# A change to a kernel

A Trainium2 kernel in raw Bass. Each change is traced through the code before it is run; then its result is given, and at the end why.

## The inputs

From the reference program:

~~~python
kernel_name = 'mk_gnn_preln_d4_gnn_r32_b95f37'
~~~

The reference program's inputs, by name, type and shape:

~~~text
x: float32 [3125, 256]
src: int32 [50000]
dst: int32 [50000]
edge_type_16: int32 [50000]
L0_gnn_W1: float32 [256, 256]
L0_gnn_b1: float32 [256]
L0_gnn_W2: float32 [256, 256]
L0_gnn_b2: float32 [256]
L0_gnn_a: float32 [1]
L1_gnn_relvectors: float32 [16, 256]
L1_gnn_w_ih: float32 [768, 256]
L1_gnn_w_hh: float32 [768, 256]
L1_gnn_b_ih: float32 [768]
L1_gnn_b_hh: float32 [768]
L2_gnn_W: float32 [256, 256]
L2_gnn_b: float32 [256]
L2_gnn_gamma: float32 [256]
L2_gnn_beta: float32 [256]
L3_gnn_weight: float32 [256, 256]
L3_gnn_attn_l: float32 [4, 64]
L3_gnn_attn_r: float32 [4, 64]
~~~

## The kernel

This version passes the check below. Parts that the changes do not touch are left out, as marked.

~~~python
import math
from collections import namedtuple
from contextlib import ExitStack
import concourse.bass as bass
from concourse import mybir
F32, BF16, F16 = mybir.dt.float32, mybir.dt.bfloat16, mybir.dt.float16
F8, I32, U32, U16 = mybir.dt.float8e4, mybir.dt.int32, mybir.dt.uint32, mybir.dt.uint16
ALU = mybir.AluOpType
ACT = mybir.ActivationFunctionType
AX = mybir.AxisListType
NODES, EDGES, FEAT, RELS, HEADS = 3125, 50000, 256, 16, 4
P = 125
TILES = NODES // P
CHUNKS = EDGES // P
PITCH = 128
ROW = TILES * PITCH
WORDS = PITCH // 4
WIN = 25
WPT = P // WIN
WINDOWS = NODES // WIN
KEYS = TILES * WIN
HALF_A = 13
QUAD, BULK = 4, 8
KW = 640
RELW = 160
HALVES = 314
EVEN, ODD = float(0x38), float(0x3800)
SLOT = 128
BATCH = 5
def capacities():
    out = []
    for n in range(WINDOWS):
        share = math.sqrt((n + 1) / WINDOWS) - math.sqrt(n / WINDOWS)
        mean = EDGES * share
        out.append(math.ceil((mean + 5 * math.sqrt(mean * (1 - share))) / SLOT))
    return out
CAP = capacities()
FIRST = [sum(CAP[:n]) for n in range(WINDOWS + 1)]
SLOTS = FIRST[WINDOWS]
GROUPS = -(-SLOTS // SLOT)
PADDED = EDGES + (max(CAP) + 1) * SLOT
# ... lines 42 to 74 left out
        self.eng, self.sem, self.per_tile, self.n = eng, sem, per_tile, 0
# ... lines 76 to 79 left out
    def link(self, ins):
        self.n += 1
        assert self.n <= self.per_tile
        ins.then_inc(self.sem, 1)
        self.eng.wait_ge(self.sem, self.base + self.n)
        return self
class Kernel:
    def __init__(self, nc, ctx, d):
# ... lines 88 to 93 left out
        self.adj_all = sb("adj", [128, TILES, ROW], F8)
        self.adj = self.adj_all[0:P, :, :]
# ... lines 96 to 163 left out
        quads = [self.big[:, QUAD * KW * n:QUAD * KW * (n + 1)] for n in range(2)] + [flat8[:, 0:QUAD * KW]]
        self.key_half, self.key_byte = (self.big[:, 2 * QUAD * KW + 4 * GROUPS * SLOT * n:2 * QUAD * KW + 4 * GROUPS * SLOT * (n + 1)]
                                        .bitcast(F32) for n in range(2))
        self.hot_keys = [q.rearrange("p (u n) -> p u n", u=QUAD) for q in quads]
# ... lines 168 to 170 left out
        at = 4 * QUAD * KW
        self.iota_keys = self.big[:, at:at + 2 * KW].bitcast(F16)
        self.iota_lo = self.big[:, at + 2 * KW:at + 2 * KW + 512].bitcast(F32)
        at = 4 * FEAT
        self.key_hi = self.work[:, at:at + GROUPS * SLOT]
        at += GROUPS * SLOT
        self.key_low = self.work[:, at:at + 3 * GROUPS * SLOT // 2].bitcast(F16).rearrange("p (k s) -> p k s", k=3)
        at += 3 * GROUPS * SLOT // 2
# ... lines 179 to 182 left out
    def sem(self, name):
        self.phase_sems.append(self.nc.alloc_semaphore(name=name))
        return self.phase_sems[-1]
# ... lines 186 to 197 left out
def edge_sums(k, name, x, key, other, value, outdegree=False):
# ... lines 199 to 209 left out
    with nc.Block() as block:
# ... lines 211 to 245 left out
        def _(dve):
            def run(general):
# ... lines 248 to 251 left out
                with dve.Fori(0, TILES) as i:
                    with dve.Fori(0, CHUNKS // DEEP) as h:
                        for slot in range(DEEP):
# ... lines 255 to 258 left out
                            v.tensor_scalar(oh[slot], iota[:, 0:P], keyf[slot], offset[:, bass.ds(i, 1)],
                                            ALU.subtract, ALU.is_equal).then_inc(hot, 1)
# ... lines 261 to 310 left out
def main(k, built):
# ... lines 312 to 316 left out
    slots = k.big[0:P, :].rearrange("p (t j c) -> p t j c", t=4, c=PITCH)
    cols = k.adj.rearrange("p j (t c) -> p j t c", c=PITCH)
# ... lines 319 to 339 left out
    D = sems("deg_", "plus_one root pads")
# ... lines 341 to 347 left out
    G = sems("gru_", "acc copied turned turned_out product rz read gates pre new x var rstd nmr h hi lo diagonal")
    hold_in = [k.sem(f"gru_hold{n}") for n in range(len(hold))]
    x_in = k.sems("cell_x_in")
    C = sems("gcn_", "acc copied product read var rstd x var2 rstd2 nmr2 h turned turned_out product_z z left")
# ... lines 352 to 357 left out
    flat = k.adj[:, :, :].rearrange("p t c -> p (t c)")
# ... lines 359 to 371 left out
    def sync(sp):
# ... lines 373 to 413 left out
        sp.wait_ge(built["used"], SLOTS)
# ... lines 415 to 462 left out
    def gpsimd(pool):
# ... lines 464 to 477 left out
        pool.wait_ge(built["used"], SLOTS)
        g.memset(slots[:, :, :, P:PITCH], 0.0).then_inc(D["pads"], 1)
        pool.wait_ge(D["plus_one"], 1)
        g.tensor_tensor(k.dinv[:, 0:TILES], k.dinv[:, 0:TILES], k.mhalf[:, 0:TILES], ALU.pow).then_inc(D["root"], 1)
# ... lines 482 to 495 left out
    def tensor(pe):
        def flip(f):
# ... lines 498 to 503 left out
            for j in range(j0, j1):
                last = pe.matmul(k.ps[0:P, f % 4, (j - j0) * P:(j - j0 + 1) * P], k.adj[:, i, PITCH * j:PITCH * j + P],
# ... lines 506 to 539 left out
        def mean2(i, j0, j1):
            if j0 == 0 and i >= 4:
                pe.wait_ge(M["t"], i - 3)
            for j in range(j0, j1):
                if i == 0 and j in (0, EARLY):
                    pe.wait_ge(A["lo"], EARLY if j == 0 else TILES)
                last = pe.matmul(k.ps[0:P, i % 4, :], k.adj[:, j, PITCH * i:PITCH * i + P], k.pairA[:, j, :],
# ... lines 547 to 581 left out
        def turn_hold(p):
# ... lines 583 to 590 left out
            last.then_inc(G["turned"], 1)
# ... lines 592 to 628 left out
        def turn_h(i):
# ... lines 630 to 635 left out
            last.then_inc(C["turned"], 1)
# ... lines 637 to 716 left out
        for n in range(BATCH):
# ... lines 718 to 720 left out
    def scalar(act):
# ... lines 722 to 773 left out
        def turned_out(p):
            act.wait_ge(G["turned"], p + 1)
# ... lines 776 to 799 left out
        def norm_x(i):
            act.wait_ge(C["nmr2"], i + 1)
            if i >= 2:
                act.wait_ge(C["turned"], i - 1)
            s.activation(k.ho[i % 2][:, :], k.x3[:, i, :], ACT.Relu, bias=k.st2[i % 2][:, 10:11],
                         scale=k.st2[i % 2][:, 9:10]).then_inc(C["h"], 1)
        def turned_h_out(i):
            act.wait_ge(C["turned"], i + 1)
# ... lines 808 to 886 left out
    def vector(dve):
        v = nc.vector
        stt = v.scalar_tensor_tensor
        own = Chain(dve, k.sem("main_own"), 100000).tile(0)
# ... lines 891 to 938 left out
        def overlay(i):
            own.link(v.tensor_tensor(k.over, k.over, k.adj[:, i, :].bitcast(U32), ALU.bitwise_or))
# ... lines 941 to 954 left out
        def low_m(i):
            dve.wait_ge(M["hi"], i + 1)
            v.tensor_tensor(k.pairB[:, i, FEAT:2 * FEAT], k.t[i % 2], k.pairB[:, i, 0:FEAT], ALU.subtract).then_inc(M["lo"], 1)
# ... lines 958 to 979 left out
        def low_h(i):
            dve.wait_ge(B["hi"], i + 1)
            stt(out=k.pairA[:, i, FEAT:2 * FEAT], in0=k.ho[i % 2][:, :], scalar=UP, in1=k.pairA[:, i, 0:FEAT],
                op0=ALU.mult, op1=ALU.subtract).then_inc(B["lo"], 1)
        def biases(i):
# ... lines 985 to 989 left out
            stt(out=k.adj[:, i, PITCH * i:PITCH * i + P], in0=k.ident[:, 0:P], scalar=1.0 / CNT, in1=k.adj[:, i, PITCH * i:PITCH * i + P],
# ... lines 991 to 1034 left out
        dve.wait_ge(D["root"], 1)
# ... lines 1036 to 1057 left out
                low_g(2 * p - 1)
            if p + 1 < NP:
                scale(p + 1)
        own.link(v.tensor_scalar(k.rsD4[:, 0:TILES], k.rsD[:, 0:TILES], UP / CNT, k.gunscale[:, :], ALU.mult, ALU.mult))
        after_g(TILES - 1)
        low_g(TILES - 1)
        dve.wait_ge(built["padded"], 1)
        dve.wait_ge(A["lo"], TILES)
        own.link(v.memset(k.over, 0))
        for i in range(TILES):
            overlay(i)
            combine(i)
            low_m(i)
            if i == 0:
                source_keys()
        ballot()
        skip_bias(0)
        for i in range(TILES):
            after_x(i)
            if i + 1 < TILES:
                skip_bias(i + 1)
            low_h(i)
        for i in range(TILES):
            biases(i)
            if i >= 1:
                cell(i - 1)
            reset(i)
            if i >= 1:
                low_s(i - 1)
        cell(TILES - 1)
        low_s(TILES - 1)
        for i in range(TILES):
            norm_c(i)
        for n, (t0, t1) in enumerate(SPREAD):
            dve.wait_ge(T["spread"], n + 1)
            v.tensor_scalar(equal[:, t0:t1, :], k.ps[0:P, 1 + n % 3, 0:P * (t1 - t0)].rearrange("p (t e) -> p t e", e=P), k.index[0:P, :],
                            None, ALU.is_equal).then_inc(T["equal"], 1)
        dve.wait_ge(T["numbers"], 1)
        here = mask.rearrange("p (e t) -> p e t", t=TILES)
        own.link(v.tensor_tensor(here, k.number[:, 0:TILES].unsqueeze(1).to_broadcast([P, TILES, TILES]),
                                   k.src_key[:, 0, :].unsqueeze(2).to_broadcast([P, TILES, TILES]), ALU.is_equal))
        for n in range(BATCH):
            tiles = slice(5 * n, 5 * n + 5)
            dve.wait_ge(T["found"], n + 1)
            own.link(v.tensor_tensor(picked.rearrange("p (e t h) -> p e t h", e=5, h=HEADS),
                                       k.ps[0:P, 1 + n, 0:500].rearrange("p (e t h) -> p e t h", e=5, h=HEADS),
                                       here[:, tiles, :].unsqueeze(3).to_broadcast([P, 5, TILES, HEADS]), ALU.mult))
            own.link(v.tensor_reduce(al[:, tiles, :], picked.rearrange("p (e t h) -> p e h t", e=5, h=HEADS), AX.X, ALU.add))
        verdict()
        for n, (t0, t1) in enumerate(PART):
            PT = t1 - t0
            a, f, x = al[:, t0:t1, :], far[:, t0:t1, :], k.x3[:, t0:t1, :]
            most = k.st[0][:, 0:PT]
            dve.wait_ge(gathered[n], 16 * PT)
            own.link(v.tensor_tensor(a, a, f[:, :, FEAT:FEAT + HEADS], ALU.add))
            own.link(stt(out=a, in0=a, scalar=0.01, in1=a, op0=ALU.mult, op1=ALU.max))
            own.link(v.tensor_reduce(most, a, AX.X, ALU.max))
            v.tensor_tensor(a, a, most.unsqueeze(2).to_broadcast([P, PT, HEADS]), ALU.subtract).then_inc(T["shifted"], 1)
            dve.wait_ge(T["raised"], n + 1)
            own.link(v.tensor_reduce(most, a, AX.X, ALU.add))
            own.link(v.reciprocal(most, most))
            own.link(v.tensor_tensor(a, a, most.unsqueeze(2).to_broadcast([P, PT, HEADS]), ALU.mult))
            own.link(v.tensor_tensor(near[:, 0:FEAT * PT].rearrange("p (t h c) -> p t h c", h=HEADS, c=DH),
                                       f[:, :, 0:FEAT].rearrange("p t (h c) -> p t h c", h=HEADS),
                                       a.unsqueeze(3).to_broadcast([P, PT, HEADS, DH]), ALU.mult))
            sums = total[:, 0:DH * PT].rearrange("p (t c) -> p t c", c=DH)
            own.link(v.tensor_reduce(sums, near[:, 0:FEAT * PT].rearrange("p (t h c) -> p t c h", h=HEADS, c=DH), AX.X, ALU.add))
            v.tensor_tensor(x.rearrange("p t (h c) -> p t h c", h=HEADS), x.rearrange("p t (h c) -> p t h c", h=HEADS),
                            sums.unsqueeze(2).to_broadcast([P, PT, HEADS, DH]), ALU.add).then_inc(T["done"], 1)
    return Stage(sync, gpsimd, vector, scalar, tensor)
def build(k):
    nc, d = k.nc, k.d
    last_in, row_in = k.sem("build_last_in"), nc.alloc_semaphore(name="build_row_in")
    x_in = [k.sem(f"build_x{n}") for n in range(BATCH)]
    small_in, rel_in, h_out = k.sem("build_small_in"), k.sem("build_rel_in"), k.sem("build_h_out")
    iotas, runs, padded = k.sem("build_iotas"), k.sem("build_runs"), k.sem("build_padded")
    first_known, start_known, placed, indexed = (k.sem("build_" + n) for n in ("first", "start", "placed", "indexed"))
    edges_in = [nc.alloc_semaphore(name=f"build_edges{g}") for g in range(GROUPS)]
    keyed, turned, key_out = k.sem("build_keyed"), k.sem("build_turned"), k.sem("build_key_out")
    var, rstd, nmr = k.sem("build_var"), k.sem("build_rstd"), k.sem("build_nmr")
# ... lines 1138 to 1143 stand in the diff
    def area(n, width):
        return temp[:, n * SG:n * SG + width]
    raw = temp[:, 0:3 * SG].bitcast(I32).rearrange("p (g e k) -> p g e k", g=GROUPS, k=3)
    raw_rows = temp[:, 0:3 * SG].bitcast(I32).rearrange("p (g n) -> p g n", g=GROUPS)
    tile, lo_key, rel_key, din, hi_key = (area(3 + n, SG).rearrange("p (g e) -> p g e", e=SLOT) for n in range(5))
    win_of, chosen, mark = area(8, SG), area(9, SG), area(10, SG)
    ends, near = area(11, CHUNKS).bitcast(I32), area(12, P).bitcast(I32)
    col = area(13, 64)
    pidx, thresh, count, count_i, near_count, before, at2 = (col[:, n:n + 1] for n in (0, 1, 2, 3, 4, 5, 6))
    rhs = col[:, 8:10]
    slot_at, slot_f, slot_i = col[:, 10:10 + GROUPS], col[:, 20:20 + GROUPS], col[:, 30:30 + GROUPS].bitcast(I32)
    where = col[:, 40:40 + 2 * GROUPS].rearrange("p (g k) -> p g k", k=2)
    stats = k.ln[:, 0:6 * TILES].rearrange("p (t k) -> p t k", k=6)
    moments = k.ln[:, 6 * TILES:8 * TILES].rearrange("p (t k) -> p t k", k=2)
    neg_mean, spread, dev, shift = (k.ln[:, n * TILES:(n + 1) * TILES] for n in (8, 9, 10, 11))
    per = TILES // BATCH
    def sync(sp):
        sp.dma_start(ends[0:P, :], d["dstT"][P - 1:P, :].rearrange("o c -> (o c)").partition_broadcast(P)).then_inc(last_in, 16)
        for n in range(BATCH):
            sp.dma_start(k.xall[:, per * n:per * (n + 1), :], d["x"][:, per * n:per * (n + 1), :]).then_inc(x_in[n], 16)
        sp.dma_start(k.rel[:, :], d["relv"][:, :]).then_inc(rel_in, 16)
        for n in range(BATCH):
            sp.wait_ge(h_ready, per * (n + 1))
            settle(sp, k)
            sp.dma_start(d["h0p"][:, per * n:per * (n + 1), :], k.xall[:, per * n:per * (n + 1), :]).then_inc(h_out, 16)
        sp.wait_ge(h_out, 16 * BATCH)
        sp.wait_ge(small_in, 48)
        sp.wait_ge(rel_in, 16)
    def gpsimd(pool):
        g = nc.gpsimd
        def iota(out, pattern, base, step):
            return g.iota(out, pattern=pattern, base=base, channel_multiplier=step, allow_small_or_imprecise_dtypes=True)
        def root(n):
            part = slice(per * n, per * (n + 1))
            pool.wait_ge(var, n + 1)
            g.tensor_tensor(dev[:, part], spread[:, part], k.mhalf[:, part], ALU.pow).then_inc(rstd, 1)
            pool.wait_ge(rstd, n + 1)
            g.tensor_tensor(shift[:, part], neg_mean[:, part], dev[:, part], ALU.mult).then_inc(nmr, 1)
        def gather(n):
            g.indirect_dma_start(raw_rows[:, n, :], None, d["edges"],
                                 bass.IndirectOffsetOnAxis(ap=slot_i[:, n:n + 1], axis=0)).then_inc(edges_in[n], 16)
        iota(thresh, [[0, 1]], 0, WIN)
        iota(pidx, [[0, 1]], 0, 1)
        iota(k.iota_lo, [[1, 128]], 0, 0).then_inc(iotas, 1)
        g.memset(k.mhalf[:, :], -0.5)
        n = 0
        while n < WINDOWS:
            same = 1
            while n + same < WINDOWS and CAP[n + same] == CAP[n]:
                same += 1
            iota(win_of[:, FIRST[n]:FIRST[n + same]], [[1, same], [0, CAP[n]]], n, 0)
            n += same
        g.memset(win_of[:, SLOTS:SG], float(2 * WINDOWS))
        iota(slot_at, [[SLOT * SLOT, GROUPS]], 0, SLOT).then_inc(runs, 1)
        pool.wait_ge(first_known, 1)
        g.indirect_dma_start(near[0:P, :], None, d["dst_rows"],
                             bass.IndirectOffsetOnAxis(ap=count_i[0:P, :].bitcast(I32), axis=0)).then_inc(row_in, 16)
        iota(k.iota_keys, [[1, KW]], 0, 0)
        g.memset(k.ones[:, :], 1.0).then_inc(runs, 1)
        root(0)
        pool.wait_ge(indexed, 1)
        for n in range(GROUPS):
# ... lines 1206 to 1219 stand in the diff
        own = Chain(dve, ok, 1000).tile(0)
        def count_of(out, x, y, width):
            return v.tensor_scalar(mark[0:P, 0:width], x, y, 0.0, ALU.is_lt, ALU.add, accum_out=out)
        def moments_of(n):
            dve.wait_ge(x_in[n], 16)
            part = slice(per * n, per * (n + 1))
            for i in range(per * n, per * (n + 1)):
                last = v.bn_stats(stats[:, i, :], k.xall[:, i, :])
            own.link(last)
            for i in range(per * n, per * (n + 1)):
                last = v.bn_aggr(moments[:, i, :], stats[:, i, :])
            own.link(last)
            v.tensor_scalar(neg_mean[:, part], moments[:, part, 0], -1.0, None, ALU.mult)
            v.tensor_scalar(spread[:, part], moments[:, part, 1], EPS, 1.0 / UP ** 2, ALU.add, ALU.mult).then_inc(var, 1)
        def keys(a, b):
            for n in range(a, b):
                dve.wait_ge(edges_in[n], 16)
            g = slice(a, b)
            src, dst, rel = (raw[:, g, :, n] for n in range(3))
            base = where[:, g, 1:2].to_broadcast([128, b - a, SLOT])
            v.tensor_copy(rel_key[:, g, :], rel)
            own.link(v.tensor_tensor(din[:, g, :], dst, base, ALU.subtract))
            own.link(v.tensor_scalar(tile[:, g, :], src, 0.5, 1.0 / P, ALU.add, ALU.mult))
            own.link(v.tensor_scalar(tile[:, g, :], tile[:, g, :], -0.5, None, ALU.add))
            own.link(v.tensor_scalar(tile[:, g, :], tile[:, g, :], 12582912.0, None, ALU.add))
            own.link(v.tensor_scalar(tile[:, g, :], tile[:, g, :], -12582912.0, None, ALU.add))
            stt(out=lo_key[:, g, :], in0=tile[:, g, :], scalar=-float(P), in1=src, op0=ALU.mult, op1=ALU.add)
            stt(out=hi_key[:, g, :], in0=din[:, g, :], scalar=float(TILES), in1=tile[:, g, :], op0=ALU.mult,
                op1=ALU.add).then_inc(keyed, b - a)
        def magnitudes():
            scratch, mag = k.st[1], k.work[:, 0:2 * FEAT].rearrange("f (c n) -> f c n", c=KC)
            absb = k.t[0]
            dve.wait_ge(small_in, 48)
            dve.wait_ge(runs, 2)
            stt(out=mag, in0=k.W1[:, :, :], scalar=-1.0, in1=k.W1[:, :, :], op0=ALU.mult, op1=ALU.max).then_inc(abs_ready, 1)
            stt(out=absb, in0=k.b1[:, :], scalar=-1.0, in1=k.b1[:, :], op0=ALU.mult, op1=ALU.max)
            own.link(stt(out=scratch[:, 1:2], in0=k.slope[:, :], scalar=-1.0, in1=k.slope[:, :], op0=ALU.mult, op1=ALU.max))
            own.link(v.tensor_scalar(scratch[:, 1:2], scratch[:, 1:2], 1.0, None, ALU.max))
        def scales():
            scratch, absb = k.st[1], k.t[0]
            dve.wait_ge(bound, 1)
            own.link(stt(out=absb, in0=k.ps[0:P, 5, 0:FEAT], scalar=16.0, in1=absb, op0=ALU.mult, op1=ALU.add))
            own.link(v.tensor_reduce(scratch[:, 0:1], absb, AX.X, ALU.max))
            own.link(v.tensor_scalar(scratch[:, 0:1], scratch[:, 0:1], scratch[:, 1:2], None, ALU.mult))
            own.link(v.tensor_scalar(scratch[:, 0:1], scratch[:, 0:1], 2.0 ** -60, None, ALU.max))
            own.link(v.tensor_scalar(scratch[:, 2:3].bitcast(I32), scratch[:, 0:1].bitcast(I32), 0x7F800000, None,
                                     ALU.bitwise_and))
            own.link(v.tensor_scalar(scratch[:, 3:4], scratch[:, 2:3], 2.0 ** -14, None, ALU.mult))
            own.link(v.reciprocal(k.gscale[:, :], scratch[:, 3:4]))
            v.tensor_scalar(k.gunscale[:, :], scratch[:, 3:4], CNT, None, ALU.mult)
            own.link(v.tensor_tensor(k.gslope[:, :], k.gscale[:, :], k.slope[:, :], ALU.mult))
        def halves(a, b):
            dve.wait_ge(key_out, b)
            part = slice(SLOT * a, SLOT * b)
            hi, half, byte = k.key_hi[:, part], k.key_half[:, part], k.key_byte[:, part]
            own.link(v.tensor_scalar(half, hi, 0.5, -0.25, ALU.mult, ALU.add))
# ... lines 1276 to 1282 stand in the diff
            part = slice(BULK * m, BULK * (m + 1))
            v.tensor_tensor(k.hot_lo[m % 2], k.iota_keys[:, 0:128].unsqueeze(1).to_broadcast([128, BULK, 128]),
                            k.key_low[:, 0, part].unsqueeze(2).to_broadcast([128, BULK, 128]), ALU.is_equal)
            v.tensor_tensor(k.hot_rel[m % 2].rearrange("p u (a b) -> p u a b", b=32)[:, :, 0:5:4, 0:WIN],
                            k.iota_keys[:, 0:WIN].unsqueeze(1).unsqueeze(1).to_broadcast([128, BULK, 2, WIN]),
                            k.key_low[:, 1:3, part].rearrange("p k u -> p u k").unsqueeze(3).to_broadcast([128, BULK, 2, WIN]),
                            ALU.is_equal)
# ... lines 1290 to 1296 stand in the diff
            last.then_inc(hot, 1)
        def inverse_degree(i):
            dve.wait_ge(deg_in, i + 1)
            v.tensor_copy(k.indeg[:, i:i + 1], k.ps[0:P, 4 + i % 2, 256:257])
            own.link(v.tensor_scalar(k.rsB[:, i:i + 1], k.ps[0:P, 4 + i % 2, 256:257], 1.0, 1.0 / CNT, ALU.max, ALU.mult))
            v.reciprocal(k.rsB[:, i:i + 1], k.rsB[:, i:i + 1]).then_inc(deg_out, 1)
        def combine(i):
            dve.wait_ge(aw_out, i + 1)
            wait_past(dve, lo, i - 1)
            stt(out=k.t[i % 2], in0=k.ps[0:P, 6 + i % 2, FEAT:2 * FEAT], scalar=k.rsB[:, i:i + 1], in1=k.aw[i % 2],
                op0=ALU.mult, op1=ALU.add).then_inc(t_ready, 1)
        v.memset(k.rel_area.bitcast(U32), 0)
        v.memset(k.odeg8[:, :], 0.0)
        dve.wait_ge(iotas, 1)
        own.link(v.tensor_scalar(k.ident_all[:, :], k.iota_lo, pidx, None, ALU.is_equal))
        v.tensor_copy(k.identb[:, :], k.ident)
        dve.wait_ge(last_in, 16)
        own.link(count_of(count[0:P, :], ends[0:P, :], thresh[0:P, :], CHUNKS))
        own.link(v.tensor_scalar(count[0:P, :], count[0:P, :], float(CHUNKS - 1), None, ALU.min))
        v.tensor_copy(count_i[0:P, :].bitcast(I32), count[0:P, :]).then_inc(first_known, 1)
        dve.wait_ge(runs, 1)
        own.link(v.tensor_scalar(chosen[0:P, :], win_of[0:P, :], pidx[0:P, :], None, ALU.is_equal))
        own.link(count_of(before[0:P, :], win_of[0:P, :], pidx[0:P, :], SG))
        moments_of(0)
        dve.wait_ge(row_in, 16)
        v.tensor_copy(rhs[0:P, 1:2], thresh[0:P, :])
        own.link(count_of(near_count[0:P, :], near[0:P, :], thresh[0:P, :], P))
        own.link(stt(out=at2[0:P, :], in0=count[0:P, :], scalar=float(P), in1=near_count[0:P, :], op0=ALU.mult, op1=ALU.add))
        stt(out=rhs[0:P, 0:1], in0=before[0:P, :], scalar=-float(SLOT), in1=at2[0:P, :], op0=ALU.mult,
            op1=ALU.add).then_inc(start_known, 1)
        dve.wait_ge(placed, 1)
        own.link(v.tensor_copy(where, k.ps[:, 4, 0:2 * GROUPS].rearrange("p (g k) -> p g k", k=2)))
        own.link(v.tensor_tensor(slot_f, where[:, :, 0], slot_at, ALU.add))
        own.link(v.tensor_scalar(slot_f, slot_f, float(EDGES), 3.0, ALU.min, ALU.mult))
        v.tensor_copy(slot_i, slot_f).then_inc(indexed, 1)
        magnitudes()
        moments_of(1)
        scales()
        keys(0, 1)
        tile_done, b = [FIRST[WPT * (i + 1)] for i in range(TILES)], 0
        for q in range(-(-SLOTS // QUAD)):
            if q % 2 == 0:
                if q == 0:
                    halves(0, 1)
                if QUAD * q == SLOT:
                    halves(1, GROUPS)
                bulk(q // 2)
            quad(q)
            if q in (3, 6, 10):
                moments_of({3: 2, 6: 3, 10: 4}[q])
            if q == 8:
                keys(1, GROUPS)
            while b < TILES and tile_done[b] <= QUAD * (q + 1):
                if b >= 1:
                    inverse_degree(b - 1)
                if b >= 2:
                    combine(b - 2)
                b += 1
        combine(TILES - 2)
        inverse_degree(TILES - 1)
        combine(TILES - 1)
    def scalar(act):
        s = nc.scalar
        def h(n):
            act.wait_ge(nmr, n + 1)
            for i in range(per * n, per * (n + 1)):
                s.activation(k.xall[:, i, :], k.xall[:, i, :], ACT.Relu, bias=shift[:, i:i + 1],
                             scale=dev[:, i:i + 1]).then_inc(h_own, 1)
                act.wait_ge(h_own, i + 1)
                s.activation(k.pairA[:, i, 0:FEAT], k.xall[:, i, :], ACT.Copy).then_inc(h_ready, 1)
        def key_rows(g):
            act.wait_ge(turned, g + 1)
            ps = k.ps[:, 6 + g % 2, :].rearrange("p (k s) -> p k s", k=4)
            part = slice(SLOT * g, SLOT * (g + 1))
            s.copy(k.key_hi[:, part], ps[:, 0, :])
            s.copy(k.key_low[:, :, part], ps[:, 1:4, :]).then_inc(key_out, 1)
        def evict(n):
            b, q = n // WPT, n % WPT
            act.wait_ge(used, FIRST[n + 1])
            out = k.adj[:, :, PITCH * b + WIN * q:PITCH * b + WIN * (q + 1)]
            for a, (d0, d1) in enumerate(((0, HALF_A), (HALF_A, WIN))):
                last = s.activation(out[:, :, d0:d1], k.ps[0:P, 2 * (n % 2) + a, 0:(d1 - d0) * TILES]
                                    .rearrange("p (n j) -> p j n", j=TILES), ACT.Copy, scale=1.0 / CNT, saturate=False)
            last.then_inc(evicted, 1)
            if q == WPT - 1:
                s.copy(k.CT[:, b, :], k.ps[0:RELS, 4 + b % 2, 0:P]).then_inc(ct_out, 1)
        def scale_high(i):
            act.wait_ge(acc, i + 1)
            act.wait_ge(deg_out, i + 1)
            wait_past(act, t_ready, i - 1)
            s.activation(k.aw[i % 2], k.ps[0:P, 6 + i % 2, 0:FEAT], ACT.Copy, scale=k.rsB[:, i:i + 1]).then_inc(aw_out, 1)
        def split(i):
            if i == 0:
                act.wait_ge(h_low, TILES)
                act.wait_ge(h_out, 16 * BATCH)
            act.wait_ge(t_ready, i + 1)
            s.copy(k.pairB[:, i, 0:FEAT], k.t[i % 2]).then_inc(hi, 1)
        act.dma_start(k.W1[:, :, :], d["W1"].rearrange("(c f) n -> f c n", f=128)).then_inc(small_in, 16)
        act.dma_start(k.b1[:, :], d["b1"].partition_broadcast(P)).then_inc(small_in, 16)
        act.dma_start(k.slope[:, :], d["a"].partition_broadcast(P)).then_inc(small_in, 16)
        h(0)
        key_rows(0)
        h(1)
        h(2)
        for g in range(1, GROUPS):
            key_rows(g)
        for n in range(WINDOWS):
            b, q = n // WPT, n % WPT
            evict(n)
            if n < BATCH - 3:
                h(3 + n)
            if q == 0 and b >= 2:
                scale_high(b - 2)
            if q == 2 and b >= 3:
                split(b - 3)
        split(TILES - 3)
        scale_high(TILES - 2)
        split(TILES - 2)
        scale_high(TILES - 1)
        split(TILES - 1)
    def tensor(pe):
        def agg(i, j0, j1):
            if j0 == 0:
                pe.wait_ge(evicted, WPT * (i + 1))
                if i == 0:
                    pe.wait_ge(h_low, TILES)
                wait_past(pe, t_ready, i - 1)
            for j in range(j0, j1):
                last = pe.matmul(k.ps[0:P, 6 + i % 2, :], k.adj[:, j, PITCH * i:PITCH * i + P], k.pairA[:, j, :],
                                 start=(j == 0), stop=(j == TILES - 1))
            if j1 == TILES:
                last.then_inc(acc, 1)
        def in_degree(i):
            pe.wait_ge(ct_out, i + 1)
            pe.matmul(k.ps[0:P, 4 + i % 2, 256:257], k.CT[:, i, :], k.ones[0:RELS, 0:1], start=True,
                      stop=True).then_inc(deg_in, 1)
        def window(n):
            b, q = n // WPT, n % WPT
            wait_past(pe, evicted, n - 1)
            if q == 0:
                wait_past(pe, deg_out, b - 1)
            bank = 2 * (n % 2)
            for s in range(FIRST[n], FIRST[n + 1]):
                if s == 9 * QUAD:
                    for g in range(1, GROUPS):
# ... lines 1442 to 1447 stand in the diff
                for a, (d0, d1) in enumerate(((0, HALF_A), (HALF_A, WIN))):
                    pe.matmul(k.ps[0:128, bank + a, 0:(d1 - d0) * TILES], low, keys[:, d0 * TILES:d1 * TILES], start=start,
                              stop=True, skip_group_check=True)
                pe.matmul(k.ps[0:128, 4 + b % 2, WIN * q:WIN * (q + 1)], rel[:, 0:128], rel[:, 128:128 + WIN], start=start,
                          stop=True, skip_group_check=True).then_inc(used, 1)
        def turn_keys(g):
            pe.wait_ge(keyed, g + 1)
            wait_past(pe, key_out, g - 1)
            for n, x in enumerate((hi_key, lo_key, rel_key, din)):
                last = pe.transpose(k.ps[:, 6 + g % 2, SLOT * n:SLOT * (n + 1)], x[:, g, :], k.ident_all[:, :])
            last.then_inc(turned, 1)
        pe.wait_ge(start_known, 1)
        for g in range(GROUPS):
            last = pe.matmul(k.ps[:, 4, 2 * g:2 * (g + 1)], chosen[0:P, SLOT * g:SLOT * (g + 1)], rhs[0:P, :], start=True, stop=True)
        last.then_inc(placed, 1)
        pe.wait_ge(abs_ready, 1)
        mag = k.work[:, 0:2 * FEAT].rearrange("f (c n) -> f c n", c=KC)
        for c in range(KC):
            last = pe.matmul(k.ps[0:P, 5, 0:FEAT], k.ones[:, :], mag[:, c, :], start=(c == 0), stop=(c == KC - 1))
        last.then_inc(bound, 1)
        turn_keys(0)
        for n in range(WINDOWS):
            b, q = n // WPT, n % WPT
            window(n)
            if b >= 1:
                if q == 1:
                    in_degree(b - 1)
                    agg(b - 1, 0, 5)
                elif q >= 2:
                    agg(b - 1, *((5, 12), (12, 19), (19, 25))[q - 2])
        in_degree(TILES - 1)
        agg(TILES - 1, 0, TILES)
    return Stage(sync, gpsimd, vector, scalar, tensor), {"used": used, "evicted": evicted, "lo": lo, "padded": padded, "rel_in": rel_in,
                                                         "averaged": t_ready, "degrees": deg_out}
def restore(k):
    nc, d = k.nc, k.d
    loaded, fixed, halved, own, stored = (k.sem("restore_" + n) for n in ("loaded", "fixed", "halved", "own", "stored"))
    with nc.Block() as block:
        @block.sync
        def _(sp):
            sp.dma_start(k.W1[:, :, :], d["W1"].rearrange("(c f) n -> f c n", f=128)).then_inc(fixed, 16)
            sp.dma_start(k.rel[:, :], d["relv"][:, :]).then_inc(fixed, 16)
            for i in range(TILES):
                sp.wait_ge(stored, 16 * i)
                sp.dma_start(k.t[0], d["h0p"][:, i, :]).then_inc(loaded, 16)
                sp.wait_ge(halved, i + 1)
                sp.dma_start(rows(d["h0"], i), k.t[1]).then_inc(stored, 16)
            sp.wait_ge(stored, 16 * TILES)
            sp.wait_ge(fixed, 32)
        @block.vector
        def _(dve):
            v = nc.vector
            chain = Chain(dve, own, 1000).tile(0)
            chain.link(v.memset(k.adj[:, :, :].bitcast(U32), 0))
            for i in range(TILES):
                dve.wait_ge(loaded, 16 * (i + 1))
                chain.link(v.tensor_copy(k.pairA[:, i, 0:FEAT], k.t[0]))
                chain.link(v.tensor_tensor(k.pairA[:, i, FEAT:2 * FEAT], k.t[0], k.pairA[:, i, 0:FEAT], ALU.subtract))
                v.tensor_scalar(k.t[1], k.t[0], 1.0 / UP, None, ALU.mult).then_inc(halved, 1)
def relations(k):
    nc, d = k.nc, k.d
    DEEP = 4
    loaded = [k.sem(f"rel_indexed{m}") for m in range(DEEP)]
    made, hot, summed, out_ready, counted, ok = (k.sem("rel_" + n) for n in ("made", "hot", "summed", "out", "counted", "ok"))
    iota, offset, zero = k.work[0:P, 0:128], k.work[0:P, 128:160], k.work[0:P, 256:512]
    ends = [k.work[0:P, 160 + 2 * n:162 + 2 * n].bitcast(I32) for n in range(DEEP)]
    keyf = [k.work[0:P, 160 + 2 * DEEP + 2 * n:162 + 2 * DEEP + 2 * n] for n in range(DEEP)]
    oh = [k.work[0:P, 512 + 128 * n:512 + 128 * n + P] for n in range(DEEP)]
    rh = [k.work[0:P, 512 + 128 * (DEEP + n):512 + 128 * (DEEP + n) + RELS] for n in range(DEEP)]
    with nc.Block() as block:
        @block.sync
        def _(sp):
            def run(general):
                if not general:
                    return
                with sp.Fori(0, TILES) as i:
                    with sp.Fori(0, CHUNKS // DEEP) as h:
                        for slot in range(DEEP):
                            c = DEEP * h + slot
                            sp.wait_ge(summed, CHUNKS * i + c + 1)
# ... lines 1528 to 1542 left out
        def _(dve):
            def run(general):
# ... lines 1545 to 1548 left out
                with dve.Fori(0, TILES) as i:
                    with dve.Fori(0, CHUNKS // DEEP) as h:
                        for slot in range(DEEP):
# ... lines 1552 to 1555 left out
                            v.tensor_scalar(rh[slot], iota[:, 0:RELS], keyf[slot][:, 1:2], None, ALU.is_equal)
                            v.tensor_scalar(oh[slot], iota[:, 0:P], keyf[slot][:, 0:1], offset[:, bass.ds(i, 1)],
                                            ALU.subtract, ALU.is_equal).then_inc(hot, 1)
# ... lines 1559 to 1596 left out
def degrees(k):
    nc = k.nc
    have_b, root, ok = k.sem("deg2_have_b"), k.sem("deg2_root"), k.sem("deg2_ok")
    n = slice(0, TILES)
    with nc.Block() as block:
        @block.gpsimd
        def _(pool):
            nc.gpsimd.memset(k.big[0:P, 0:2 * ROW].bitcast(U32), 0)
            pool.wait_ge(have_b, 1)
            nc.gpsimd.tensor_tensor(k.dinv[:, n], k.dinv[:, n], k.mhalf[:, n], ALU.pow).then_inc(root, 1)
        @block.vector
        def _(dve):
            v = nc.vector
            v.tensor_scalar(k.dinv[:, n], k.indeg[:, n], 1.0, None, ALU.add).then_inc(have_b, 1)
            dve.wait_ge(root, 1)
# ... lines 1612 to 1708 left out
def aggregate(k, pe, par, half, src, extra_ready=None, columns=None):
    settle(pe, k)
    if columns is None:
        a = k.blk[par][:, :].rearrange("p (j c) -> p j c", c=PITCH)
    else:
        a = k.adj[:, :, PITCH * columns:PITCH * (columns + 1)]
# ... lines 1715 to 1740 left out
def scatter_mean(k, name, src, first):
    nc, d = k.nc, k.d
    S = {n: k.sem(f"{name}_{n}") for n in (
        "row", "flipped", "flip_a", "flip_v", "degree", "scale", "blk", "acc", "aw", "t", "turned", "tT", "product",
# ... lines 1745 to 1751 left out
    GROUPS = [(4 * g, min(4 * g + 4, TILES)) for g in range((TILES + 3) // 4)]
    with nc.Block() as block:
# ... lines 1754 to 1784 left out
        def _(pool):
            def copy_row(i, par, half):
                wait_past(pool, S["flipped"], len(GROUPS) * (i - 1))
                wait_past(pool, S["degree"], i - 1)
                nc.gpsimd.tensor_copy(k.row[par][:, :].bitcast(U32),
                                      k.adj[:, bass.ds(i, 1), :].bitcast(U32).rearrange("p o w -> p (o w)")
                                      ).then_inc(S["row"], 1)
            def root(i, par, half):
                inverse_deviation(k, pool, i, k.st[par], S["var"], S["rstd"], S["nmr"])
            pipelined(pool, [(0, copy_row)] if first else [(3, root)])
        @block.tensor
        def _(pe):
            def run(general):
                def flip(i, par, half):
                    pe.wait_ge(S["row"], i + 1)
                    row = k.row[par][:, :].rearrange("p (j c) -> p j c", c=PITCH)
                    for g, (j0, j1) in enumerate(GROUPS):
# ... lines 1802 to 1817 left out
                def turn_t(i, par, half):
                    pe.wait_ge(S["t"], i + 1)
                    wait_past(pe, S["tT"], i)
                    turn(k, pe, S, i, par, 2, 0, k.t[par], None).then_inc(S["turned"], 1)
# ... lines 1822 to 1828 left out
        def _(act):
            s = nc.scalar
            def flip_out(i, par, half):
                wait_past(act, S["acc"], i - 1)
                wait_slot(act, kept, par, half)
                blk = k.blk[par][:, :].rearrange("p (j c) -> p j c", c=PITCH)
                for g in (0, 2, 4, 6):
                    j0, j1 = GROUPS[g]
                    act.wait_ge(S["flipped"], len(GROUPS) * i + g + 1)
# ... lines 1838 to 1841 left out
            def degree(i, par, half):
# ... lines 1843 to 1845 left out
                row, out = (x[:, :].rearrange("p (j c) -> p j c", c=PITCH)[:, :, 0:P] for x in (k.row[par], k.junk))
# ... lines 1847 to 1860 left out
            def tT_out(i, par, half):
                act.wait_ge(S["turned"], i + 1)
# ... lines 1863 to 1880 left out
        def _(dve):
# ... lines 1882 to 1885 left out
            def flip_out(i, par, half):
                wait_past(dve, S["acc"], i - 1)
                wait_slot(dve, kept, par, half)
                blk = k.blk[par][:, :].rearrange("p (j c) -> p j c", c=PITCH)
                for g in (1, 3, 5):
                    j0, j1 = GROUPS[g]
                    dve.wait_ge(S["flipped"], len(GROUPS) * i + g + 1)
# ... lines 1893 to 1904 left out
            def combine(i, par, half):
                dve.wait_ge(S["aw"], i + 1)
                wait_past(dve, S["turned"], i - 1)
# ... lines 1908 to 1943 left out
            def low_h(i, par, half):
                dve.wait_ge(S["hi"], i + 1)
                stt(out=k.pairA[:, bass.ds(i, 1), FEAT:2 * FEAT], in0=k.ho[par][:, :].unsqueeze(1), scalar=UP,
                    in1=k.pairA[:, bass.ds(i, 1), 0:FEAT], op0=ALU.mult, op1=ALU.subtract).then_inc(S["lo"], 1)
            pipelined(dve, ([(0, flip_out), (0, scale)] if first else []) +
                      [(5, low_g if first else low_h), (agg_lag + 3, after_g if first else after_x),
# ... lines 1950 to 1955 left out
def gru(k):
    nc, d = k.nc, k.d
    S = {n: k.sem("gru_" + n) for n in ("acc", "aw", "t", "turned", "tT", "product", "u", "x", "hi",
# ... lines 1959 to 1965 left out
    with nc.Block() as block:
        @block.sync
        def _(sp):
            def load(i, par, half):
                wait_past(sp, S["turned"], i - 1)
# ... lines 1971 to 1989 left out
        def _(pool):
            def root(i, par, half):
                inverse_deviation(k, pool, i, k.st[par], S["var"], S["rstd"], S["nmr"], k.dinvu)
            pipelined(pool, [(5, root)])
        @block.tensor
        def _(pe):
            def run(general):
# ... lines 1997 to 1999 left out
                def turn_both(i, par, half):
# ... lines 2001 to 2008 left out
                    turn(k, pe, S, i, par, 2 + par, 2 * P, k.hin[par], None).then_inc(S["turned"], 1)
# ... lines 2010 to 2022 left out
        def _(act):
# ... lines 2024 to 2028 left out
            def tT_out(i, par, half):
                act.wait_ge(S["turned"], i + 1)
# ... lines 2031 to 2049 left out
        def _(dve):
# ... lines 2051 to 2053 left out
            def combine(i, par, half):
                dve.wait_ge(S["aw"], i + 1)
                wait_past(dve, S["turned"], i - 1)
# ... lines 2057 to 2083 left out
            def low(i, par, half):
# ... lines 2085 to 2087 left out
            pipelined(dve, [(7, low), (5, cell), (4, reset), (3, biases), (0, combine)])
# ... lines 2089 to 2106 left out
def gcn(k):
    nc, d = k.nc, k.d
    S = {n: k.sem("gcn_" + n) for n in ("acc", "aw", "t", "turned", "tT", "product", "u", "x", "y", "var", "rstd", "nmr", "h",
# ... lines 2110 to 2114 left out
    with nc.Block() as block:
# ... lines 2116 to 2142 left out
        def _(pe):
            def run(general):
# ... lines 2145 to 2147 left out
                def turn_t(i, par, half):
                    pe.wait_ge(S["t"], i + 1)
                    wait_past(pe, S["tT"], i)
                    turn(k, pe, S, i, par, 2, 0, k.t[par], None).then_inc(S["turned"], 1)
# ... lines 2152 to 2166 left out
        def _(act):
# ... lines 2168 to 2173 left out
            def tT_out(i, par, half):
                act.wait_ge(S["turned"], i + 1)
# ... lines 2176 to 2199 left out
        def _(dve):
# ... lines 2201 to 2203 left out
            def combine(i, par, half):
# ... lines 2205 to 2207 left out
                wait_past(dve, S["turned"], i - 1)
# ... lines 2209 to 2234 left out
def attention(k):
# ... lines 2236 to 2240 left out
    far = k.adj[:, :, :].rearrange("p t c -> p (t c)")[:, 0:4 * TILES * ZW].bitcast(F32).rearrange("p (t z) -> p t z", z=ZW)
    prod = k.adj[:, :, :].rearrange("p t c -> p (t c)")[:, 4 * TILES * ZW:4 * TILES * ZW + 4 * PT * FEAT].bitcast(F32)
# ... lines 2243 to 2381 left out
~~~

## The check

Each version is built for the chip and then run in the instruction-level simulator with its race detector on. The run must end, and the outputs must be finite and agree with the reference within bounds. A version can fail by a data race, a semaphore race, a deadlock, NaN or inf, wrong values, a read of memory that it has not written, or a refusal by the build. The simulator fills memory that was never written with NaN and refuses most reads of bytes that still belong to an earlier tile. The race detector takes semaphore waits and drains, with what follows from them, as order. Queue order serves between TensorE's matmuls and transposes, except in the row-tile case below; on another engine it does not order a compute instruction's write after an earlier compute instruction's read, whatever the distance. It also counts as data races, when nothing orders them, two engines on one PSUM bank and 32-partition quadrant, reads included; two matmuls from different row tiles of one tiling mode into one bank and quadrant; and two Pool instructions in which different Q7 cores both read or both write the same 16 partitions, the cores being counted from each operand's start partition. A wait on an engine's compute instruction covers its earlier compute instructions. Most reads of SBUF or PSUM bytes last written under another tensor's name are refused, padding included.

## Change 1, to the kernel above

~~~diff
--- before.py
+++ after.py
@@ -1138,6 +1138,7 @@
     h_own, h_ready, h_low = k.sem("build_h_own"), k.sem("build_h"), k.sem("build_h_low")
     abs_ready, bound, ok = k.sem("build_abs"), k.sem("build_bound"), k.sem("build_ok")
     hot, used, evicted, ct_out = (k.sem("build_" + n) for n in ("hot", "used", "evicted", "ct_out"))
+    halved, fourth = k.sem("build_halved"), k.sem("build_fourth")
     deg_in, deg_out, acc, aw_out, t_ready, hi, lo = (k.sem("build_" + n) for n in ("deg_in", "deg_out", "acc", "aw", "t", "hi", "lo"))
     temp = k.adj_all[:, :, :].rearrange("p t c -> p (t c)").bitcast(F32)
     SG = SLOT * GROUPS
@@ -1206,14 +1207,34 @@
             gather(n)
         for n in range(1, BATCH):
             root(n)
-        for i in range(TILES):
+        def fourth_of(q):
+            s = QUAD * q + QUAD - 1
+            if QUAD * q == 0:
+                pool.wait_ge(halved, 1)
+            if QUAD * q == SLOT:
+                pool.wait_ge(halved, GROUPS)
+            if q >= 3:
+                pool.wait_ge(used, QUAD * (q - 2))
+            g.tensor_scalar(k.hot_keys[q % 3][:, QUAD - 1, 0:HALVES * 2].bitcast(U16), k.iota_keys[:, 0:HALVES],
+                            k.key_half[:, s:s + 1], k.key_byte[:, s:s + 1], ALU.is_equal, ALU.mult).then_inc(fourth, 1)
+        def low_h(i):
             pool.wait_ge(h_ready, i + 1)
             g.tensor_tensor(k.pairA[:, i, FEAT:2 * FEAT], k.xall[:, i, :], k.pairA[:, i, 0:FEAT], ALU.subtract).then_inc(h_low, 1)
-        pool.wait_ge(turned, GROUPS)
-        g.memset(k.adj.rearrange("p j (t c) -> p j t c", c=PITCH)[:, :, :, P:PITCH], 0.0).then_inc(padded, 1)
-        for i in range(TILES):
+        def low_m(i):
             pool.wait_ge(hi, i + 1)
             g.tensor_tensor(k.pairB[:, i, FEAT:2 * FEAT], k.t[i % 2], k.pairB[:, i, 0:FEAT], ALU.subtract).then_inc(lo, 1)
+        tile_done, low = [FIRST[WPT * (i + 1)] for i in range(TILES)], 0
+        for q in range(-(-SLOTS // QUAD)):
+            fourth_of(q)
+            if q < TILES:
+                low_h(q)
+            if QUAD * q == SLOT:
+                g.memset(k.adj.rearrange("p j (t c) -> p j t c", c=PITCH)[:, :, :, P:PITCH], 0.0).then_inc(padded, 1)
+            while low + 3 < TILES and tile_done[low + 3] <= QUAD * q:
+                low_m(low)
+                low += 1
+        for i in range(low, TILES):
+            low_m(i)
     def vector(dve):
         v = nc.vector
         stt = v.scalar_tensor_tensor
@@ -1276,7 +1297,8 @@
             own.link(v.tensor_scalar(half, half, 12582912.0, None, ALU.add))
             own.link(v.tensor_scalar(half, half, -12582912.0, None, ALU.add))
             own.link(stt(out=byte, in0=half, scalar=-2.0, in1=hi, op0=ALU.mult, op1=ALU.add))
-            own.link(v.tensor_scalar(byte, byte, ODD - EVEN, EVEN, ALU.mult, ALU.add))
+            v.tensor_scalar(byte, byte, ODD - EVEN, EVEN, ALU.mult, ALU.add).then_inc(halved, b - a)
+            dve.wait_ge(halved, b)
         def bulk(m):
             if m >= 2:
                 dve.wait_ge(used, BULK * (m - 1))
@@ -1290,7 +1312,7 @@
         def quad(q):
             if q >= 3:
                 dve.wait_ge(used, QUAD * (q - 2))
-            for u in range(QUAD):
+            for u in range(QUAD - 1):
                 s = QUAD * q + u
                 last = v.tensor_scalar(k.hot_keys[q % 3][:, u, 0:HALVES * 2].bitcast(U16), k.iota_keys[:, 0:HALVES],
                                        k.key_half[:, s:s + 1], k.key_byte[:, s:s + 1], ALU.is_equal, ALU.mult)
@@ -1442,6 +1464,8 @@
                         turn_keys(g)
                 if s % QUAD == 0 or s == FIRST[n]:
                     pe.wait_ge(hot, s // QUAD + 1)
+                if s % QUAD == QUAD - 1:
+                    pe.wait_ge(fourth, s // QUAD + 1)
                 start = s == FIRST[n]
                 low, keys = k.hot_lo[s // BULK % 2][:, s % BULK, :], k.hot_keys[s // QUAD % 3][:, s % QUAD, :]
                 rel = k.hot_rel[s // BULK % 2][:, s % BULK, :]
~~~

### Trace

1. The diff, hunk by hunk.
 - Hunk 1 adds semaphores `halved` and `fourth`.
 - Hunk 2 rewrites the tail of `gpsimd`. It adds `fourth_of(q)`, which writes row `QUAD - 1` of `k.hot_keys[q % 3]` from `iota_keys`, `key_half` and `key_byte`. The low parts of `pairA`, most of those of `pairB` and the padding memset become steps of one loop over q.
 - Hunk 3 makes the last write of `halves` increment `halved` by `b - a` and wait for `b`, in place of a link.
 - Hunk 4 shortens the vector `quad` loop to u = 0, 1, 2.
 - Hunk 5 makes the tensor queue wait on `fourth` before each slot with `s % QUAD == QUAD - 1`.

2. Sizes. WINDOWS = 3125 // 25 = 125. For window 0, share = sqrt(1/125) = 0.0894 and mean = 4472. Then 5 * sqrt(4472 * 0.9106) is about 319, and 4791 / 128 = 37.4, so CAP[0] = 38. The sum of CAP lies around 550, so GROUPS is about 5, and the loop over q takes about 137 trips.

3. `halved` counts. `halves(0, 1)` adds 1 and waits for 1. `halves(1, GROUPS)` adds GROUPS - 1 and waits for GROUPS. `fourth_of(0)` waits for 1, and q = 32 (QUAD * q = 128 = SLOT) waits for GROUPS. All increments come from one engine and each wait asks for the full total so far. The removed `own.link` counted itself, so later link values in that chain stay consistent. The wait that it gave is replaced by `dve.wait_ge(halved, b)`. The counts agree.

4. Does the new Pool write have its inputs? `key_half` and `key_byte` are ordered by `halved`. `iota_keys` is written by Pool itself before `g.memset(k.ones[:, :], 1.0).then_inc(runs, 1)`. The vector queue passes `dve.wait_ge(runs, 2)` in `magnitudes()` before `halves`, so the wait on `halved` carries that order back to Pool. All operands lie in SBUF, which Pool may touch. The form (fp16 in, U16 out, two fp32 per-partition scalars) is the one `quad` issues on the vector engine; the Trainium skill does not state a Pool rule against it.

5. Is the reuse of a quad buffer guarded? `fourth_of(q)` for q >= 3 waits `used >= QUAD * (q - 2)`. At q = 3 the buffer is that of quad 0, slots 0 to 3, and `used` at 4 says that slot 3's last matmul is done. At q = 4 it is 8, for slots 4 to 7. This is the same count as the vector guard, and the rows that the two engines write are disjoint. The reuse is ordered.

6. Tensor side. Slot 3 of window 0 meets `pe.wait_ge(fourth, 1)`, since 3 // 4 + 1 = 1. Slot 7 asks for 2. `fourth_of(0)` gives the first increment. Slots 0, 1 and 2 need only `hot >= 1`, which the vector queue gives after quad 0. So without `fourth_of(0)`, `used` reaches exactly 3 and stops.

7. When does Pool reach `fourth_of(0)`? The unchanged lines in front of the new code are the question:
 `for n in range(1, BATCH):`
 `    root(n)`
 BATCH = 5, so root(1) to root(4) stand on the Pool queue before the first `fourth_of`. `root(n)` starts with `pool.wait_ge(var, n + 1)`. So Pool needs `var` at 2, 3, 4 and 5 in turn before it can issue `fourth_of(0)`.

8. Who raises `var`? Only `moments_of(n)` on the vector queue, once per call, in `.then_inc(var, 1)`. `moments_of(0)` runs before the placement and `moments_of(1)` after `magnitudes()`, both before the quad loop, so `var` = 2 there and root(1) passes. The other three come from the quad loop:
 `if q in (3, 6, 10):`
 `    moments_of({3: 2, 6: 3, 10: 4}[q])`
 and stand after `quad(q)`. So `var` = 3 comes only after `quad(3)` has been issued.

9. The vector loop by hand.
 - q = 0: `halves(0, 1)`, `bulk(0)`, `quad(0)`, no wait on `used`; `hot` = 1 and `halved` = 1.
 - q = 1: `quad(1)`, no wait on `used`.
 - q = 2: `bulk(1)` with m = 1, below the limit of its `if m >= 2`, then `quad(2)` with no wait on `used`.
 - q = 3: `quad(3)` starts with `if q >= 3: dve.wait_ge(used, QUAD * (q - 2))`, which asks for `used >= 4`.
 `used` = 4 needs the matmuls of slot 3. By step 6 slot 3 needs `fourth >= 1`.

10. Is there a way out of that ring? The waits are:
 - vector at `quad(3)` waits for `used >= 4`, from the tensor engine's slot 3;
 - the tensor engine at slot 3 waits for `fourth >= 1`, from `fourth_of(0)` on Pool;
 - Pool in root(2) waits for `var >= 3`, from `moments_of(2)`, which is behind `quad(3)` on the vector queue.
 Each wait stands in front of its successor on its own engine's single instruction stream, and no other printed line increments `used`, `fourth` or `var`. CAP[0] = 38, so slot 3 lies in window 0 and cannot be passed over. Before the change slot 3 waited on `hot` alone, the vector queue produced all four rows, and Pool could sit in its roots without stopping anyone. The ring is closed on every schedule.

11. The remaining places, briefly. The scalar engine also needs `nmr` at 3 for `h(2)`, which comes from root(2), so it stops after `h(1)`. It holds no key to the ring. `low_h(q)` at q = 15 would need `h(3)`, which follows `evict(0)`, thus `used >= 38`; slots 0 to 37 need `fourth` up to 9, given by q = 8, so that place would not close a second ring. The memset at q = 32 comes after `halved` reached GROUPS, which follows `key_out`, hence `turned` for every group, so the dropped explicit wait on `turned` is still implied. `low_m(low)` is held back until `tile_done[low + 3] <= QUAD * q`; none of this is reached.

12. Weighing. No earlier fault shows among the instructions that run up to the stop: quads 0 to 2 write fresh buffers, and slots 0 to 2 read rows 0 to 2, covered by `hot`. The build has no evident ground to refuse, as the added operands are in SBUF and of a form used elsewhere. The certain fault is the three-engine ring: root(2) on `var`, `quad(3)` on `used`, slot 3 on `fourth`. The forecast is that the run stops with the engines waiting on each other, before any output is written.

Verdict before the run: it deadlocks (chance of passing: 3 in 100).

### Result

The version deadlocked.

~~~text
DeadlockException: Deadlock detected!
simulate(): machine quiescent with 76 timeline(s) still parked — deadlock:
  core 0 I-1653: parked on SemWait { wait: SyncWait { sync_type: semaphore, id: 136, ant_name: Some("build_used"), wait_mode: sem_ge_imm, wait_value: Some(4), wait_reg: None }, receive_overhead_ns: 7 }
  core 0 I-5479: parked on SemWait { wait: SyncWait { sync_type: semaphore, id: 128, ant_name: Some("build_nmr"), wait_mode: sem_ge_imm, wait_value: Some(3), wait_reg: None }, receive_overhead_ns: 8 }
[cut]
~~~

## Trying a fix

Step 10 of the trace names this ring. I-1653 is parked on `build_used` at 4, which is the guard of `quad(3)`; the parked wait on `build_nmr` at 3 is I-5479's, which is `h(2)` behind `root(2)`. The message is cut before the tensor engine's wait on `fourth`.

~~~diff
--- before.py
+++ after.py
@@ -1206,6 +1206,5 @@
         for n in range(GROUPS):
             gather(n)
-        for n in range(1, BATCH):
-            root(n)
+        root(1)
         def fourth_of(q):
             s = QUAD * q + QUAD - 1
@@ -1226,5 +1225,8 @@
         tile_done, low = [FIRST[WPT * (i + 1)] for i in range(TILES)], 0
         for q in range(-(-SLOTS // QUAD)):
-            fourth_of(q)
+            if QUAD * q + QUAD - 1 < SLOTS:
+                fourth_of(q)
+            if q in (3, 6, 10):
+                root({3: 2, 6: 3, 10: 4}[q])
             if q < TILES:
                 low_h(q)
~~~

`root(2)`, `root(3)` and `root(4)` now follow `fourth_of` at q = 3, 6 and 10. The matching `moments_of` need `used` at 4, 16 and 32, for which `fourth_of(7)` and earlier ones suffice. `low_h(10)` comes after `root(2)`. The bound on `SLOTS` drops a last row that no matmul reads and `used` would not order; it is inert if `SLOTS` divides by four. Left-out areas, such as `flat8`, remain a risk of a hidden race. Chance of passing: 82 in 100.

The patched version passed the check.

The run confirms that roots 2, 3 and 4, issued behind `fourth_of(q)` at q = 3, 6 and 10, end the deadlock in the simulator; the patched version was not run on a chip. The patch cures the fault and keeps the change. The need for the bound `QUAD * q + QUAD - 1 < SLOTS` is unproven.

## Why change 1 failed

An instruction may stand ahead of a producer on one queue only if its own wait can be met without that producer. The root loop, unchanged from the passing kernel, broke this once `fourth_of(0)` was put behind it. Before, the vector queue made all four rows, and `hot` alone admitted slot 3.

A chip would hang too (not run): the Trainium skill's "Debugging Trainium Hangs" names unsatisfiable semaphore waits as a cause of hangs.

The trace in hindsight. The forecast of a deadlock was right, and by the real cause; steps 7 to 10 decided it.

Step 10 overstates one thing: before the change Pool "could sit in its roots without stopping anyone". The scalar engine was held at `h(2)` meanwhile, waiting for `nmr` at 3; it merely was not needed for slot 3.

The patched version keeps `fourth_of`, `halved`, the moved memset and `low_m`, so the doubts of steps 4, 5 and 11 on operands, reuse and order are settled for the check, with the last row's call bounded by `SLOTS`. The ring rests on printed lines; that all operands lie in SBUF (step 4) leans on allocations that are left out.

To carry over. When a share of a produced operand moves to another engine's queue, list every wait that already stands ahead of it there and follow each to its producer. If that producer sits behind a wait on the operand's consumer that cannot be met without the part of the share still queued behind, the queues deadlock.
